# A change to a kernel

A Trainium2 kernel in raw Bass. Each change is traced through the code before it is run; then its result is given, and at the end why.

## The inputs

The reference program's inputs, by name, type and shape:

~~~text
L0_attn_hidden_states: float32 [4, 1024, 128]
L0_attn_W_in: float32 [512, 128]
L0_attn_W_out: float32 [128, 256]
L0_attn_conv_w_fwd: float32 [256, 4]
L0_attn_conv_b_fwd: float32 [256]
L0_attn_Wx_fwd: float32 [96, 256]
L0_attn_Wdt_fwd: float32 [256, 64]
L0_attn_bdt_fwd: float32 [256]
L0_attn_A_log_fwd: float32 [256, 16]
L0_attn_D_fwd: float32 [256]
L0_attn_conv_w_rev: float32 [256, 4]
L0_attn_conv_b_rev: float32 [256]
L0_attn_Wx_rev: float32 [96, 256]
L0_attn_Wdt_rev: float32 [256, 64]
L0_attn_bdt_rev: float32 [256]
L0_attn_A_log_rev: float32 [256, 16]
L0_attn_D_rev: float32 [256]
L0_ffn_weight: float32 [128, 128]
L0_ffn_ln_gamma: float32 [128]
L0_ffn_ln_beta: float32 [128]
~~~

## The kernel

This version passes the check below. Parts that the changes do not touch are left out, as marked.

~~~python
import concourse.bass as bass
from concourse import mybir
from contextlib import ExitStack
BATCH, SEQ, MODEL = 4, 1024, 128
INNER, STATES, TAPS, RANK = 256, 16, 4, 64
P = 128
DT = INNER // P
CHUNK = 512
CHUNKS = SEQ // CHUNK
TT = CHUNK // P
TILES = BATCH * SEQ // P
FWD, REV = 0, 1
# ... lines 13 to 24 stand in the diff
ADDED_AT = ((), (), ()) + ((0,), (1, 2)) + tuple((n - 2,) for n in range(5, STATES))
EXPS_AHEAD = 1
B_AHEAD = 3
DA_BANKS = 3
# ... lines 29 to 40 left out
def build(nc, h, w_in, w_out, conv_w_f, conv_b_f, wx_f, wdt_f, bdt_f, alog_f, d_f,
# ... lines 42 to 49 left out
    with ExitStack() as ctx:
        def sb(name, shape, dt=f32):
            return ctx.enter_context(nc.sbuf_tensor(name, shape, dt))
        def pb(name, shape):
            return ctx.enter_context(nc.psum_tensor(name, shape, f32))
        def sem(name):
# ... lines 56 to 67 stand in the diff
        d_col = sb("d_col", [P, 2, DT])
        neg_a = sb("neg_a", [P, 2, DT, STATES])
        gamma_col = sb("gamma_col", [P, 1])
        beta_col = sb("beta_col", [P, 1])
        w_raw = sb("w_raw", [P, P])
# ... lines 73 to 81 stand in the diff
        dtx = sb("dtx", [P, 2, DT, CHUNK])
        bc_parts = sb("bc_parts", [P, 2, CHUNK], bf16)
        x_dbl = sb("x_dbl", [P, CHUNK])
# ... lines 85 to 108 left out
        x1 = sb("x1", [P, TILES, P])
        xn_t = sb("xn_t", [P, TILES * P])
        part_max = sb("part_max", [P, TILES // TT])
        half = sb("half", [P, TILES])
        tiny = sb("tiny", [P, 16])
        w_in_raw = ch[:, 0, :, :].rearrange("p a t -> p (a t)")[:, 0:4 * P].rearrange("p (q m) -> p q m", q=4)
        w_out_raw = ch[:, 1, 0, 0:INNER]
# ... lines 116 to 123 left out
        y_ps = pb("y_ps", [P, DT, CHUNK])
        da_ps = pb("da_ps", [P, DA_BANKS, CHUNK])
# ... lines 126 to 133 stand in the diff
         rstd1_ready, bias1_ready, x1_ready, x1_kept, mv2_ready, rstd2_ready, bias2_ready, xn_ready, xn_ps, xn_sb, max_ready, all_max,
# ... lines 135 to 142 stand in the diff
             "rstd1_ready bias1_ready x1_ready x1_kept mv2_ready rstd2_ready bias2_ready xn_ready xn_ps xn_sb max_ready all_max "
             "w_sum w_sum_all wq_ready bias_last_ready clipped out_ps z_ready mv_last_ready "
# ... lines 145 to 148 left out
        def following(b, s):
            return (b, s + 1) if s + 1 < NG else (b + 1, 0)
        def prepares(prepare, b, s, n, last):
            nxt = following(b, s)
            if not (last and s == NG - 1):
                for stage, step in LATER_STAGES.items():
                    if step == n:
                        prepare(*nxt, stage)
            if not (last and s >= NG - 2):
                for stage, step in FIRST_STAGES.items():
                    if step == n:
                        prepare(*following(*nxt), stage)
# ... lines 161 to 172 left out
            return slice(c * CHUNK, (c + 1) * CHUNK)
        def in_scan_order(ap, s):
# ... lines 175 to 182 stand in the diff
        def last_column(s):
            return CHUNK - 1 if GROUPS[s][0] == FWD else 0
        @block.sync
        def _(sp):
            sp.dma_start(h_in[:], h_tiles[0]).then_inc(h_in_ready, 16)
            sp.dma_start(w_in_raw, w_in.rearrange("(q p) m -> p q m", p=P)).then_inc(w_in_in, 16)
# ... lines 189 to 192 left out
            def load_conv(g, loaded):
                cw, cb = directions[g][:2]
                sp.dma_start(conv_w[:, g], cw.rearrange("(a p) k -> p a k", p=P)).then_inc(loaded, 16)
                per_channel(conv_b[:, g], cb).then_inc(loaded, 16)
# ... lines 197 to 217 left out
            def store_rows(b, s):
                sp.wait_ge(x_dbl_sb, NG * b + s + 1)
                sp.dma_start(bc_rows[s], x_dbl[0:2 * STATES, :]).then_inc(rows_stored, 16)
# ... lines 221 to 231 left out
            def batch(b, first, last):
                for s in range(NG):
                    if s == 0 and not last:
                        sp.wait_ge(ht_ps, CHUNKS * (b + 1))
                        sp.dma_start(h_in[:], tokens_of(b + 1)).then_inc(h_in_ready, 16)
                    if s == 2:
                        if not first:
                            sp.wait_ge(resid_ready, CHUNKS * b)
                        sp.dma_start(h_res[:], tokens_of(b)).then_inc(h_res_ready, 16)
                    load_c(b, s, POOL_C[s][0])
                    for n in range(STATES):
# ... lines 243 to 245 left out
                        if n == ROWS_AT and not (last and s == NG - 1):
                            store_rows(*following(b, s))
# ... lines 248 to 255 left out
        def _(pool):
            nc.gpsimd.memset(ident[:], 0.0).then_inc(ident_zero, 1)
            pool.wait_ge(ident_zero, 1)
# ... lines 259 to 266 stand in the diff
            nc.gpsimd.memset(half[:], -0.5).then_inc(half_ready, 1)
            pool.wait_ge(half_ready, 1)
            def times_b(b, s, n):
# ... lines 270 to 273 left out
                if not (isinstance(group, int) and group == 0 and n < RING):
                    pool.wait_ge(scanned, DT * (STATES * group + n - RING + 1))
                nc.gpsimd.tensor_tensor(dbx[:, n % RING], dtx[:, s % 2],
                                        b_ring[:, n % RING, :].unsqueeze(1).to_broadcast([P, DT, CHUNK]),
                                        ALU.mult).then_inc(dbx_ready, 1)
            def times_c(b, s, n):
# ... lines 280 to 283 left out
                if not (isinstance(group, int) and group == 0 and n < RING):
                    pool.wait_ge(summed, STATES * group + n - RING + 1)
                nc.gpsimd.tensor_tensor(ch[:, n % RING], hs[:, n % RING],
                                        c_ring[:, slot, :].unsqueeze(1).to_broadcast([P, DT, CHUNK]),
                                        ALU.mult).then_inc(ch_pool, 1)
            def inverse_deviation(e, mv, mv_ready, rstd, rstd_ready, eps):
                pool.wait_ge(mv_ready, 2 * (e + 1))
                nc.gpsimd.tensor_tensor(rstd[:], mv[:, :, 1], half[:, 0:TT], ALU.pow).then_inc(rstd_ready, 1)
            def batch(b, first, last):
                for s in range(NG):
                    for n in range(STATES):
                        if first and s == 1 and n == 0:
                            pool.wait_ge(w_sum, 1)
                            nc.gpsimd.partition_all_reduce(tiny[:, 1:2], tiny[:, 0:1], P, REDUCE.add).then_inc(w_sum_all, 1)
# ... lines 298 to 317 left out
            for c in range(BATCH):
                pool.wait_ge(mv_last_ready, 2 * (c + 1))
                t = slice(c * TILES // BATCH, (c + 1) * TILES // BATCH)
                nc.gpsimd.tensor_tensor(rstd_last[:, t], mv_last[:, t, 1], half[:, t],
                                        ALU.pow).then_inc(rstd_last_ready, 1)
        @block.scalar
        def _(act):
            nc.scalar.preload_act_table_set(SILU)
# ... lines 326 to 339 stand in the diff
                    act.wait_ge(g_ready, CHUNKS * b)
                act.wait_ge(z_ps, DT * CHUNKS * b + j + 1)
                nc.scalar.copy(silu_z[:, a, c * CHUNK:(c + 1) * CHUNK], pre[:]).then_inc(z_raw, 1)
            def prepare(b, s, stage):
                q = NG * b + s
# ... lines 345 to 366 stand in the diff
                    if not zero:
                        act.wait_ge(u_ps, 2 * q)
                        act.wait_ge(bc_rest_ready, q)
                        act.wait_ge(rows_stored, 16 * q)
                    nc.scalar.copy(x_dbl[:], pre[:]).then_inc(x_dbl_sb, 1)
                    if not (isinstance(q, int) and q < 2):
                        act.wait_ge(c_ps_ready, vector_c(b, s - 1) if s else vector_c(b - 1, NG - 1))
                    nc.scalar.copy(bc_parts[0:64, par], pre[0:64, :]).then_inc(bc_hi, 1)
                if stage == "middle":
                    act.wait_ge(bc_rest_ready, q + 1)
                    nc.scalar.copy(bc_parts[32:64, par], bc_rest[32:64, :]).then_inc(bc_mid, 1)
                if stage in ("take u0", "take u1"):
                    a = int(stage[-1])
# ... lines 380 to 386 stand in the diff
                    act.wait_ge(u_taken, 4 * (q + 1))
                    nc.scalar.activation(sp_e[:], sp_e[:], ACT.Exp, scale=-1.0).then_inc(sp_e_ready, 1)
                if stage == "square":
                    act.wait_ge(sp_e_ready, q + 1)
                    nc.scalar.activation(sp_s[:], sp_e[:], ACT.Square, bias=minus_three_quarters[:]).then_inc(sp_square, 1)
                if stage == "ln":
                    nc.scalar.activation(sp_l[:], sp_e[:], ACT.Ln, bias=above_one[:]).then_inc(sp_l_ready, 1)
            def silu_of_z(b, c):
                act.wait_ge(z_raw, DT * CHUNKS * (b + 1))
                part = silu_z[:, :, c * CHUNK:(c + 1) * CHUNK]
                nc.scalar.activation(part, part, ACT.Silu).then_inc(silu_z_ready, 1)
            def keep_state(b, s, n):
                act.wait_ge(scanned, DT * (STATES * (NG * b + s) + n + 1))
                nc.scalar.copy(carry[:, :, n:n + 1],
                               hs[:, n % RING, :, last_column(s):last_column(s) + 1]).then_inc(carried, 1)
            def normalise(b_e, h_e):
                e = 2 * b_e + h_e
                act.wait_ge(bias1_ready, e + 1)
                for j in range(TT):
                    nc.scalar.activation(xn[:, j, :], resid[:, j, :], ACT.Identity, scale=rstd1[:, j:j + 1],
                                         bias=bias1[:, j:j + 1]).then_inc(x1_ready, 1)
            def normalise_again(b_e, h_e):
# ... lines 409 to 411 left out
                for j in range(TT):
                    nc.scalar.activation(xn[:, j, :], xn[:, j, :], ACT.Identity, scale=rstd2[:, j:j + 1],
                                         bias=bias2[:, j:j + 1]).then_inc(xn_ready, 1)
            def keep_x1(b_e, h_e):
# ... lines 416 to 419 left out
                nc.scalar.copy(dst, xn[:]).then_inc(x1_kept, 1)
            def norm_out(b_e, h_e):
# ... lines 422 to 425 left out
                nc.scalar.activation(dst, pre[:], ACT.Identity,
                                     scale=gamma_col[:], bias=beta_col[:]).then_inc(xn_sb, 1)
            def batch(b, first, last):
                for s in range(NG):
# ... lines 430 to 433 left out
                    for n in range(STATES):
# ... lines 435 to 437 left out
                        if n == FIRST_STAGES["silu"]:
                            last_half += EXPS_AHEAD
                        if n == FIRST_STAGES["silu"] + 1:
                            first_half += EXPS_AHEAD
                        for half in range(first_half, last_half + 1):
                            state, a = divmod(half, DT)
                            if half >= DA_BANKS:
                                act.wait_ge(scanned, DT * STATES * group + half - DA_BANKS + 1)
                            elif not (first and s == 0):
                                same_bank = max(k for k in range(DT * STATES) if k % DA_BANKS == half)
                                act.wait_ge(scanned, DT * STATES * (group - 1) + same_bank + 1)
                            nc.scalar.activation(da_ps[:, half % DA_BANKS, :], dt[:, s % 2, a, :], ACT.Exp,
                                                 scale=neg_a[:, g, a, state:state + 1]).then_inc(da_ready, 1)
                        if n >= 2 and s in (0, 2):
                            keep_state(b, s, n - 2)
                        elif n < 2 and s in (1, 3):
                            keep_state(b, s - 1, n - 2 + STATES)
                        if n == CLOSING["save"] and s == 1:
                            act.wait_ge(summed, STATES * group)
                            nc.scalar.copy(y_fwd[:], y_ps[:]).then_inc(y_saved, 1)
# ... lines 458 to 471 stand in the diff
                                normalise(of, h_e)
                            if n == CLOSING["scale2"]:
                                normalise_again(of, h_e)
                            if n == CLOSING["keep"]:
# ... lines 476 to 505 stand in the diff
            act.wait_ge(cols_in, 16 * 5)
            batches(act, batch)
# ... lines 508 to 512 left out
            for c in range(BATCH):
                act.wait_ge(bias_last_ready, c + 1)
                for m in range(per * c, per * (c + 1)):
                    ins = nc.scalar.activation(z_last[:, m, :], z_last[:, m, :], ACT.Identity,
                                               scale=rstd_last[:, m:m + 1], bias=bias_last[:, m:m + 1])
                ins.then_inc(final_ready, 1)
        @block.vector
        def _(dve):
            small = [0]
            def chained(ins):
                small[0] += 1
                ins.then_inc(small_dve, 1)
                dve.wait_ge(small_dve, small[0])
            dve.wait_ge(ident_ready, 1)
            chained(nc.vector.tensor_tensor(xn[:, 0, 0:32], ident[:, 0:32], ident[:, 32:64], ALU.add))
# ... lines 528 to 542 stand in the diff
                nc.vector.tensor_copy(wx_rev_t[:].rearrange("p a m -> p (a m)"), pre[:, 0:DT * P]).then_inc(weights_sb, 1)
            def constants():
                dve.wait_ge(a_exp, 1)
                nc.vector.tensor_scalar(neg_a[:], neg_a[:], -1.0, None, ALU.mult).then_inc(a_ready, 1)
                for g in range(2):
                    for a in range(DT):
                        nc.vector.tensor_scalar(diag_d[:, g, a, :], ident[:], d_col[:, g, a:a + 1], None,
                                                ALU.mult).then_inc(diag_ready, 1)
            def quantise_weight():
                dve.wait_ge(w_sum_all, 1)
                chained(nc.vector.tensor_scalar(tiny[:, 2:3], tiny[:, 1:2], 1.0 / (P * P), None, ALU.mult))
                chained(nc.vector.tensor_scalar(tiny[:, 3:4], tiny[:, 2:3], QUANT_EPS, None, ALU.add))
                chained(nc.vector.reciprocal(tiny[:, 3:4], tiny[:, 3:4]))
                chained(nc.vector.tensor_scalar(w_q[:], w_raw[:], tiny[:, 3:4], ROUND, ALU.mult, ALU.add))
                chained(nc.vector.tensor_scalar(w_q[:], w_q[:], ROUND, 1.0, ALU.subtract, ALU.min))
                nc.vector.tensor_scalar(w_q[:], w_q[:], -1.0, None, ALU.max).then_inc(wq_ready, 1)
            def prepare(b, s, stage):
# ... lines 560 to 575 stand in the diff
                    nc.vector.tensor_tensor(bc_rest[:], x_dbl[0:64, :], bc_parts[0:64, par],
                                            ALU.subtract).then_inc(bc_rest_ready, 1)
                if stage == "third":
                    dve.wait_ge(bc_mid, q + 1)
                    nc.vector.tensor_tensor(bc_parts[64:96, par], bc_rest[32:64, :], bc_parts[32:64, par],
                                            ALU.subtract).then_inc(bc_ready, 1)
                if stage == "series":
                    dve.wait_ge(sp_square, q + 1)
                    nc.vector.scalar_tensor_tensor(sp_s[:], sp_s[:], 39.0 / 16.0, sp_e[:],
                                                   ALU.add, ALU.mult).then_inc(sp_cube, 1)
                if stage == "min":
                    dve.wait_ge(sp_cube, q + 1)
                    dve.wait_ge(sp_l_ready, q + 1)
                    nc.vector.scalar_tensor_tensor(sp_s[:], sp_l[:], 3.0, sp_s[:],
                                                   ALU.mult, ALU.min).then_inc(sp_min, 1)
                if stage == "dt":
                    dve.wait_ge(sp_min, q + 1)
                    if not (isinstance(q, int) and q < 2):
                        dve.wait_ge(da_ready, DT * STATES * (q - 1))
                    nc.vector.scalar_tensor_tensor(dt[:, par], sp_s[:], 1.0 / 3.0, sp_r[:],
                                                   ALU.mult, ALU.add).then_inc(dt_ready, 1)
                if stage == "dtx":
                    dve.wait_ge(dt_ready, q + 1)
                    dve.wait_ge(xs_ready, q + 1)
                    if not (isinstance(q, int) and q < 2):
                        dve.wait_ge(dbx_ready, STATES * (q - 1))
                    nc.vector.tensor_tensor(dtx[:, par], dt[:, par], xs[:, par], ALU.mult).then_inc(dtx_ready, 1)
            def times_c(b, s, n):
# ... lines 604 to 608 left out
                nc.vector.tensor_tensor(ch[:, n % RING], hs[:, n % RING],
                                        c_ps[:, vector_c(0, s, n) % C_BANKS, :].unsqueeze(1).to_broadcast([P, DT, CHUNK]),
                                        ALU.mult).then_inc(ch_vector, 1)
# ... lines 612 to 623 left out
            def aggregate(mv, mv_ready):
                for j in range(TT):
                    ins = nc.vector.bn_aggr(mv[:, j, :], stats[:, j, :])
# ... lines 627 to 669 left out
            def batch(b, first, last):
                for s in range(NG):
# ... lines 672 to 674 left out
                    for n in range(STATES):
# ... lines 676 to 681 left out
                        for a in range(DT):
# ... lines 683 to 701 left out
                            nc.vector.tensor_tensor_scan(in_scan_order(hs[:, n % RING, a, :], s),
                                                         in_scan_order(da_ps[:, da_bank(n, a), :], s),
                                                         in_scan_order(dbx[:, n % RING, a, :], s),
                                                         initial, ALU.mult, ALU.add).then_inc(scanned, 1)
# ... lines 706 to 713 left out
                        if not (first and s == 0 and n == 0):
# ... lines 715 to 718 left out
                        if n == CLOSING["gate"] and s == 0 and not first:
# ... lines 720 to 722 left out
                        if s == 0 and not first:
# ... lines 724 to 726 left out
                        if n == CLOSING["largest"] and s == 0 and not first:
                            largest(b - 1, 1)
# ... lines 729 to 747 stand in the diff
            gate(BATCH - 1, 3)
            for n in range(STATES):
# ... lines 750 to 755 left out
            gamma, inverse, scale_in, scale_out, scale, limit, minus_limit = (tiny[:, k:k + 1] for k in range(5, 12))
# ... lines 757 to 759 left out
            nc.vector.tensor_scalar(limit, gamma, (QB - QUANT_EPS) / QB, None, ALU.mult).then_inc(small_dve, 1)
            small[0] += 1
            chained(nc.vector.tensor_scalar(minus_limit, gamma, -(QB - QUANT_EPS) / QB, None, ALU.mult))
# ... lines 763 to 777 left out
            def last_sum(c):
                t0 = c * per
                for i in range(2):
# ... lines 781 to 783 left out
                    nc.vector.scalar_tensor_tensor(z_last[:, t, :].rearrange("p t m -> p (t m)"), last_bank(j),
                                                   scale, x1[:, t, :].rearrange("p t m -> p (t m)"),
                                                   ALU.mult, ALU.add).then_inc(z_ready, 1)
# ... lines 787 to 792 left out
                for m in range(per):
                    ins = nc.vector.bn_aggr(mv_last[:, t0 + m, :], stats_last[:, t0 + m, :])
                ins.then_inc(mv_last_ready, 1)
                dve.wait_ge(mv_last_ready, 2 * c + 1)
                nc.vector.tensor_scalar(mv_last[:, t0:t0 + per, 1], mv_last[:, t0:t0 + per, 1], LN1_EPS, None,
                                        ALU.add).then_inc(mv_last_ready, 1)
            def last_bias(c):
                t = slice(c * per, (c + 1) * per)
                dve.wait_ge(rstd_last_ready, c + 1)
                nc.vector.scalar_tensor_tensor(bias_last[:, t], mv_last[:, t, 0], -1.0, rstd_last[:, t],
                                               ALU.mult, ALU.mult).then_inc(bias_last_ready, 1)
# ... lines 804 to 807 left out
            last_bias(BATCH - 1)
# ... lines 809 to 818 stand in the diff
                pe.wait_ge(raw_zero, 1)
                for a in range(DT):
                    nc.tensor.transpose(y_ps[:, 1, a * P:(a + 1) * P], w_out_raw[:, a * P:(a + 1) * P], ident[:])
                    ins = nc.tensor.transpose(y_ps[:, 1, (2 + a) * P:(3 + a) * P], wx_raw[:, 0, a * P:(a + 1) * P], ident[:])
                ins.then_inc(weights_ps, 1)
                for g in range(2):
                    for a in range(DT):
# ... lines 826 to 832 stand in the diff
            def wx_half(g, a):
                return w_mix_t[:, 2 + a, :] if g == FWD else wx_rev_t[:, a, :]
            def transpose_h(b, c):
                if c == 0:
# ... lines 837 to 883 stand in the diff
                g, c = GROUPS[s]
                pe.wait_ge(xs_ready, NG * b + s + 1)
                if pre_before:
                    pe.wait_ge(*pre_before)
                for a in range(DT):
                    ins = nc.tensor.matmul(pre[:], wx_half(g, a), xs[:, s % 2, a, :], start=a == 0, stop=a == DT - 1)
                ins.then_inc(x_dbl_ps, 1)
            def make_u(b, s, a):
                q = NG * b + s
                bank = pre[:]
                if a == 0:
# ... lines 895 to 901 stand in the diff
            def broadcast_c(b, s, n):
                group, k = NG * b + s, vector_c(0, s, n)
                if n == 0:
                    pe.wait_ge(bc_ready, group + 1)
                if not (isinstance(b, int) and b == 0 and k < C_BANKS):
                    pe.wait_ge(ch_vector, NVC * b + k - C_BANKS + 1)
                nc.tensor.matmul(c_ps[:, k % C_BANKS, :], select[:, n, :], bc_parts[:, s % 2],
                                 start=True, stop=True).then_inc(c_ps_ready, 1)
            def add_state(b, s, n):
                wait_c_product(pe, b, s, n)
                for a in range(DT):
                    ins = nc.tensor.matmul(y_ps[:, a, :], ident[:], ch[:, n % RING, a, :], start=False,
                                           stop=n == STATES - 1 and s != 1)
                ins.then_inc(summed, 1)
            def start_sum(b, s, first):
                g, c = GROUPS[s]
                if s == 0 and first:
                    pe.wait_ge(weights_sb, 2)
                    pe.wait_ge(diag_ready, 4)
                elif s == 0:
                    pe.wait_ge(g_ready, CHUNKS * b)
                elif s == 1:
                    pe.wait_ge(y_saved, b + 1)
                elif s == 3:
                    pe.wait_ge(g_ready, CHUNKS * b + 1)
                for a in range(DT):
                    nc.tensor.matmul(y_ps[:, a, :], diag_d[:, g, a, :], xs[:, s % 2, a, :], start=s != 2, stop=False)
                    if s == 3:
                        nc.tensor.matmul(y_ps[:, a, :], ident[:], y_fwd[:, a, :], start=False, stop=False)
            def output_product(b, h_e, last):
                e = 2 * b + h_e
                pe.wait_ge(g_ready, e + 1)
                if h_e == 0 and last:
                    pe.wait_ge(u_taken, 4 * NG * BATCH)
                elif h_e == 0:
                    pe.wait_ge(u_taken, 4 * (NG * (b + 1) + 1))
                elif last:
                    pe.wait_ge(xn_sb, e)
                else:
                    pe.wait_ge(u_taken, 4 * (NG * (b + 1) + 2))
                for t in range(TT):
                    for a in range(DT):
                        ins = nc.tensor.matmul(pre[:, t * P:(t + 1) * P], gated[:, a, t * P:(t + 1) * P],
                                               w_mix_t[:, a, :], start=a == 0, stop=a == DT - 1)
                ins.then_inc(o_ps, 1)
            def transpose_norm(b, h_e):
                e = 2 * b + h_e
                pe.wait_ge(xn_ready, TT * (e + 1))
# ... lines 950 to 965 stand in the diff
                        if n not in POOL_C[s]:
                            broadcast_c(b, s, n)
                        if not (last and s == NG - 1):
# ... lines 969 to 976 stand in the diff
                                output_product(of, h_e, last and s == NG - 1)
                            if n == CLOSING["transpose"]:
                                transpose_norm(of, h_e)
# ... lines 980 to 993 stand in the diff
                            add_state(b, s - 1, n - 2 + STATES)
                        elif n < 2 and not first:
                            add_state(b - 1, NG - 1, n - 2 + STATES)
                        if n == CLOSING["start sum"]:
                            start_sum(b, s, first)
                        for m in ADDED_AT[n]:
# ... lines 1000 to 1021 stand in the diff
            add_state(BATCH - 1, NG - 1, STATES - 1)
# ... lines 1023 to 1026 left out
            for j in range(2 * BATCH):
                pe.wait_ge(clipped, j + 1)
                bank = last_bank(j)
                for t in range(TT):
                    k = (j * TT + t) * P
                    ins = nc.tensor.matmul(bank[:, t * P:(t + 1) * P], xn_t[:, k:k + P], w_q[:], start=True, stop=True)
                ins.then_inc(out_ps, 1)
# ... lines 1034 to 1051 left out
~~~

## The check

Each version is built for the chip and then run in the instruction-level simulator with its race detector on. The run must end, and the outputs must be finite and agree with the reference within bounds. A version can fail by a data race, a semaphore race, a deadlock, NaN or inf, wrong values, a read of memory that it has not written, or a refusal by the build. The simulator fills memory that was never written with NaN and refuses most reads of bytes that still belong to an earlier tile.

## Change 1, to the kernel above

~~~diff
--- before.py
+++ after.py
@@ -13,12 +13,14 @@
 GROUPS = ((FWD, 0), (FWD, 1), (REV, 1), (REV, 0))
 NG = len(GROUPS)
 RING = 4
-FIRST_STAGES = {"tap0": 10, "tap1": 11, "tap2": 11, "tap3": 13, "silu": 14, "x_dbl": 15}
+TRANSPOSE_REV, COPY_REV = (4, 5), (5, 6)
+FIRST_STAGES = {"silu": 14, "x_dbl": 15}
 LATER_STAGES = {"copy x_dbl": 0, "rest": 0, "u0": 1, "u1": 2, "take u0": 2, "middle": 3, "third": 3,
                 "take u1": 4, "exp": 5, "square": 7, "series": 6, "ln": 7, "min": 7, "dt": 8, "dtx": 12}
-CONVOLVE = (11, 12, 12, 11)
-PROJECTIONS = {"z0": 6, "z1": 8, "z2": 4, "z3": 7, "h0": 8, "h1": 10, "x0": 4, "x1": 5, "x2": 8, "x3": 9}
-PROJECTIONS_READ = {"z0": 8, "z1": 10, "z2": 6, "z3": 8, "h0": 11, "h1": 12, "x0": 6, "x1": 8, "x2": 10, "x3": 12}
+CONVOLVE = ((9, 10), (8, 10), (9, 11), (6, 8))
+CONVOLVE_READ = ((10, 12), (9, 12), (10, 13), (7, 10))
+PROJECTIONS = {"z0": 5, "z1": 7, "z2": 4, "z3": 6, "h0": 4, "h1": 6}
+PROJECTIONS_READ = {"z0": 6, "z1": 8, "z2": 5, "z3": 7, "h0": 5, "h1": 8}
 CLOSING = {"save": 3, "start sum": 3, "gate": 1, "output": 4, "residual": 5, "mean1": 6, "deviation1": 6,
            "bias1": 7, "scale1": 8, "statistics2": 8, "mean2": 9, "deviation2": 9, "keep": 9,
            "bias2": 10, "scale2": 11, "transpose": 12, "affine": 14, "largest": 14}
@@ -56,12 +58,13 @@
             return ctx.enter_context(nc.semaphore(name))
         ident = sb("ident", [P, P])
         select = sb("select", [P, STATES, P], bf16)
-        w_in_t = sb("w_in_t", [P, 2 * INNER])
+        w_z_t = sb("w_z_t", [P, INNER])
+        w_conv = sb("w_conv", [P, 2, TAPS, INNER])
+        w_scaled = sb("w_scaled", [P, 2, TAPS, DT, P])
         w_mix_t = sb("w_mix_t", [P, 4, P])
         wx_rev_t = sb("wx_rev_t", [P, DT, P])
         wdt_t = sb("wdt_t", [P, 2, DT, P])
         diag_d = sb("diag_d", [P, 2, DT, P])
-        diag_conv = sb("diag_conv", [P, 2, TAPS, P])
         conv_w = sb("conv_w", [P, 2, DT, TAPS])
         conv_b = sb("conv_b", [P, 2, DT])
         bdt = sb("bdt", [P, 2, DT])
@@ -73,9 +76,8 @@
         w_q = sb("w_q", [P, P])
         h_in = sb("h_in", [P, SEQ // P, P])
         h_res = sb("h_res", [P, SEQ // P, P])
-        h_t = sb("h_t", [P, SEQ])
         PAD = TAPS - 1
-        x_pad = sb("x_pad", [P, DT, PAD + SEQ + PAD])
+        h_t = sb("h_t", [P, PAD + SEQ + PAD])
         silu_z = sb("silu_z", [P, DT, SEQ])
         xs = sb("xs", [P, 2, DT, CHUNK])
         dt = sb("dt", [P, 2, DT, CHUNK])
@@ -126,8 +128,8 @@
         c_ps = pb("c_ps", [P, 2, CHUNK])
         pre = pb("pre", [P, CHUNK])
         (w_in_in, conv_in, weights_in, dt_cols_in, cols_in, ident_zero, ident_ready, pads_ready, raw_zero, half_ready, small_dve, select_ready, weights_ps,
-         weights_sb, a_exp, a_ready, diag_ready, h_in_ready, h_res_ready, ht_ps, ht_sb, x_ps, x_sb, z_ps,
-         z_raw, silu_z_ready, diag_conv_ready, conv_ps, conv_sb, tap0, conv, xs_ready, x_dbl_ps, x_dbl_sb, bc_hi, bc_rest_ready, bc_mid, bc_ready,
+         weights_sb, a_exp, a_ready, diag_ready, h_in_ready, h_res_ready, ht_ps, ht_sb, z_ps,
+         z_raw, silu_z_ready, scaled_ready, w_conv_ps, w_conv_sb, conv_ps, conv_sb, xs_ready, x_dbl_ps, x_dbl_sb, bc_hi, bc_rest_ready, bc_mid, bc_ready,
          u_ps, u_taken, sp_e_ready, sp_l_ready, sp_square, sp_cube, sp_min, dt_ready, dtx_ready,
          rows_stored, dbx_ready, da_ready, scanned, carried, c_ps_ready, ch_vector,
          ch_pool, summed, y_saved, g_ready, o_ps, resid_ready, stats_ready, mv1_ready,
@@ -135,8 +137,8 @@
          w_sum, w_sum_all, wq_ready, bias_last_ready, clipped, out_ps, z_ready, mv_last_ready,
          rstd_last_ready, final_ready, stored) = [sem(n) for n in (
              "w_in_in conv_in weights_in dt_cols_in cols_in ident_zero ident_ready pads_ready raw_zero half_ready small_dve select_ready weights_ps "
-             "weights_sb a_exp a_ready diag_ready h_in_ready h_res_ready ht_ps ht_sb x_ps x_sb z_ps "
-             "z_raw silu_z_ready diag_conv_ready conv_ps conv_sb tap0 conv xs_ready x_dbl_ps x_dbl_sb bc_hi bc_rest_ready bc_mid bc_ready "
+             "weights_sb a_exp a_ready diag_ready h_in_ready h_res_ready ht_ps ht_sb z_ps "
+             "z_raw silu_z_ready scaled_ready w_conv_ps w_conv_sb conv_ps conv_sb xs_ready x_dbl_ps x_dbl_sb bc_hi bc_rest_ready bc_mid bc_ready "
              "u_ps u_taken sp_e_ready sp_l_ready sp_square sp_cube sp_min dt_ready dtx_ready "
              "rows_stored dbx_ready da_ready scanned carried c_ps_ready ch_vector "
              "ch_pool summed y_saved g_ready o_ps resid_ready stats_ready mv1_ready "
@@ -175,8 +177,6 @@
             return ap if GROUPS[s][0] == FWD else ap[:, ::-1]
         def da_bank(n, a):
             return (DT * n + a) % DA_BANKS
-        def first_x_bank(j):
-            return (da_ps[:, 0, :], da_ps[:, 1, :], c_ps[:, 0, :], c_ps[:, 1, :])[j]
         def last_bank(j):
             return (c_ps[:, 0, :], c_ps[:, 1, :], y_ps[:, 0, :], y_ps[:, 1, :],
                     da_ps[:, 0, :], da_ps[:, 1, :], da_ps[:, 2, :], pre[:])[j]
@@ -259,8 +259,8 @@
             nc.gpsimd.affine_select(out=ident[:], in_=ident[:], compare_op=ALU.not_equal, fill=1.0, base=0,
                                     pattern=[[-1, P]], channel_multiplier=1).then_inc(ident_ready, 1)
             nc.gpsimd.memset(wdt_raw[:, :, :, 0:RANK], 0.0).then_inc(raw_zero, 1)
-            nc.gpsimd.memset(x_pad[:, :, 0:PAD], 0.0).then_inc(pads_ready, 1)
-            nc.gpsimd.memset(x_pad[:, :, PAD + SEQ:], 0.0).then_inc(pads_ready, 1)
+            nc.gpsimd.memset(h_t[:, 0:PAD], 0.0).then_inc(pads_ready, 1)
+            nc.gpsimd.memset(h_t[:, PAD + SEQ:], 0.0).then_inc(pads_ready, 1)
             nc.gpsimd.memset(bc_parts[:], 0.0).then_inc(pads_ready, 1)
             nc.gpsimd.memset(above_one[:], 1.0 + 2.0 ** -23).then_inc(pads_ready, 1)
             nc.gpsimd.memset(minus_three_quarters[:], -0.75).then_inc(pads_ready, 1)
@@ -326,14 +326,11 @@
             def copy_ht(b, c):
                 act.wait_ge(ht_ps, CHUNKS * b + c + 1)
                 bank = c_ps[:, c, :] if isinstance(b, int) and b == 0 else pre[:]
-                nc.scalar.copy(h_t[:, c * CHUNK:(c + 1) * CHUNK], bank).then_inc(ht_sb, 1)
-            def copy_x(b, j):
-                c, a = divmod(j, DT)
-                if j == 0 and not (isinstance(b, int) and b == 0):
-                    act.wait_ge(conv, (TAPS - 1) * NG * b)
-                act.wait_ge(x_ps, DT * CHUNKS * b + j + 1)
-                bank = first_x_bank(j) if isinstance(b, int) and b == 0 else pre[:]
-                nc.scalar.copy(x_pad[:, a, PAD + c * CHUNK:PAD + (c + 1) * CHUNK], bank).then_inc(x_sb, 1)
+                nc.scalar.copy(h_t[:, PAD + c * CHUNK:PAD + (c + 1) * CHUNK], bank).then_inc(ht_sb, 1)
+            def copy_w_conv(g, half):
+                act.wait_ge(w_conv_ps, 2 * g + half + 1)
+                bank = y_ps[:, half, :] if g == FWD else pre[:]
+                nc.scalar.copy(w_conv[:, g, 2 * half:2 * half + 2, :].rearrange("p k e -> p (k e)"), bank).then_inc(w_conv_sb, 1)
             def copy_z(b, j):
                 a, c = divmod(j, CHUNKS)
                 if j == 0 and not (isinstance(b, int) and b == 0):
@@ -345,22 +342,15 @@
                 g, c = GROUPS[s]
                 par = s % 2
                 zero = isinstance(q, int) and q == 0
-                if stage == "tap0":
-                    act.wait_ge(x_sb, DT * (CHUNKS * b + (1 if s == 0 else CHUNKS)))
-                    if zero:
-                        act.wait_ge(pads_ready, 5)
-                    if not (isinstance(q, int) and q < 2):
+                if stage in ("take conv0", "take conv1"):
+                    a = int(stage[-1])
+                    act.wait_ge(conv_ps, DT * q + a + 1)
+                    if a == 0 and not (isinstance(q, int) and q < 2):
                         act.wait_ge(summed, STATES * (q - 2) + 1)
                         act.wait_ge(dtx_ready, q - 1)
-                    at = c * CHUNK + (0 if g == FWD else 2 * PAD)
-                    nc.scalar.activation(xs[:, par, 1, :], x_pad[:, 1, at:at + CHUNK], ACT.Identity,
-                                         scale=conv_w[:, g, 1, 0:1], bias=conv_b[:, g, 1:2]).then_inc(tap0, 1)
-                if stage == "take conv":
-                    act.wait_ge(conv_ps, q + 1)
-                    nc.scalar.activation(xs[:, par, 0, :], pre[:], ACT.Identity, bias=conv_b[:, g, 0:1]).then_inc(conv_sb, 1)
+                    nc.scalar.activation(xs[:, par, a, :], pre[:], ACT.Identity, bias=conv_b[:, g, a:a + 1]).then_inc(conv_sb, 1)
                 if stage == "silu":
-                    act.wait_ge(conv_sb, q + 1)
-                    act.wait_ge(conv, (TAPS - 1) * (q + 1))
+                    act.wait_ge(conv_sb, DT * (q + 1))
                     nc.scalar.activation(xs[:, par], xs[:, par], ACT.Silu).then_inc(xs_ready, 1)
                 if stage == "copy x_dbl":
                     act.wait_ge(x_dbl_ps, q + 1)
@@ -380,7 +370,7 @@
                     act.wait_ge(u_ps, 2 * q + a + 1)
                     if not zero and a == 0:
                         act.wait_ge(dt_ready, q)
-                    u = first_x_bank(3) if zero and a else pre[:]
+                    u = c_ps[:, 1, :] if zero and a else pre[:]
                     nc.scalar.activation(sp_e[:, a], u, ACT.Abs, bias=bdt[:, g, a:a + 1]).then_inc(u_taken, 1)
                     nc.scalar.activation(sp_r[:, a], u, ACT.Relu, bias=bdt[:, g, a:a + 1]).then_inc(u_taken, 1)
                 if stage == "exp":
@@ -458,14 +448,10 @@
                         for j in range(DT * CHUNKS):
                             if n == PROJECTIONS_READ[f"z{j}"] and s == j // 2:
                                 copy_z(b, j)
-                        if s == 1 and not last:
+                        if s == 2 and not last:
                             for c in range(CHUNKS):
                                 if n == PROJECTIONS_READ[f"h{c}"]:
                                     copy_ht(b + 1, c)
-                        if s == 2 and not last:
-                            for j in range(DT * CHUNKS):
-                                if n == PROJECTIONS_READ[f"x{j}"]:
-                                    copy_x(b + 1, j)
                         if s == NG - 1 or (s == 0 and not first):
                             of, h_e = (b, 0) if s else (b - 1, 1)
                             if n == CLOSING["scale1"]:
@@ -476,30 +462,30 @@
                                 keep_x1(of, h_e)
                             if n == CLOSING["affine"]:
                                 norm_out(of, h_e)
-                        if n == CONVOLVE[s] + 2 and not (last and s >= NG - 2):
-                            prepare(*following(*following(b, s)), "take conv")
+                        if first and s == 0 and n in COPY_REV:
+                            copy_w_conv(REV, COPY_REV.index(n))
+                        for a in range(DT):
+                            if n == CONVOLVE_READ[s][a] and not (last and s >= NG - 2):
+                                prepare(*following(*following(b, s)), f"take conv{a}")
                         prepares(prepare, b, s, n, last)
                         if n == FIRST_STAGES["silu"]:
                             if s in (1, 2):
                                 silu_of_z(b, 2 - s)
                             nc.scalar.preload_act_table_set(EXP_LN)
             copy_ht(0, 0)
-            copy_x(0, 0)
-            copy_x(0, 1)
+            copy_w_conv(FWD, 0)
+            copy_ht(0, 1)
             act.wait_ge(conv_in, 16 * 2)
-            prepare(0, 0, "tap0")
-            prepare(0, 0, "take conv")
-            copy_ht(0, 1)
+            prepare(0, 0, "take conv0")
+            prepare(0, 0, "take conv1")
             prepare(0, 0, "silu")
             nc.scalar.preload_act_table_set(EXP_LN)
-            copy_x(0, 2)
-            copy_x(0, 3)
-            prepare(0, 1, "tap0")
             act.wait_ge(dt_cols_in, 16 * 6)
             for stage in LATER_STAGES:
                 prepare(0, 0, stage)
             nc.scalar.activation(neg_a[:], neg_a[:], ACT.Exp).then_inc(a_exp, 1)
-            prepare(0, 1, "take conv")
+            prepare(0, 1, "take conv0")
+            prepare(0, 1, "take conv1")
             prepare(0, 1, "silu")
             nc.scalar.preload_act_table_set(EXP_LN)
             act.wait_ge(a_ready, 1)
@@ -528,15 +514,21 @@
             chained(nc.vector.tensor_tensor(xn[:, 0, 0:32], xn[:, 0, 0:32], ident[:, 64:96], ALU.add))
             nc.vector.tensor_copy(select[:], xn[:, 0, STATES:2 * STATES].unsqueeze(2).to_broadcast([P, STATES, P])
                                   ).then_inc(select_ready, 1)
-            dve.wait_ge(weights_ps, 1)
-            nc.vector.tensor_copy(w_in_t[:], y_ps[:, 0, :]).then_inc(weights_sb, 1)
-            def make_diag_conv(g):
+            def scale_w_in(g):
                 for k in range(TAPS):
-                    nc.vector.tensor_scalar(diag_conv[:, g, k, :], ident[:], conv_w[:, g, 0, k:k + 1], None,
-                                            ALU.mult).then_inc(diag_conv_ready, 1)
+                    for a in range(DT):
+                        ins = nc.vector.tensor_scalar(w_scaled[:, g, k, a, :], w_in_raw[:, a, :], conv_w[:, g, a, k:k + 1], None,
+                                                      ALU.mult)
+                    if k % 2:
+                        ins.then_inc(scaled_ready, 1)
+            dve.wait_ge(w_in_in, 16)
             dve.wait_ge(conv_in, 16 * 2)
-            make_diag_conv(FWD)
+            scale_w_in(FWD)
+            dve.wait_ge(w_conv_ps, 2)
+            nc.vector.tensor_copy(w_conv[:, FWD, 2:4, :].rearrange("p k e -> p (k e)"), y_ps[:, 1, :]).then_inc(w_conv_sb, 1)
             def copy_weights():
+                dve.wait_ge(weights_ps, 1)
+                nc.vector.tensor_copy(w_z_t[:], c_ps[:, 0, 0:INNER]).then_inc(weights_sb, 1)
                 dve.wait_ge(weights_ps, 4)
                 nc.vector.tensor_copy(w_mix_t[:].rearrange("p a m -> p (a m)"), y_ps[:, 1, :]).then_inc(weights_sb, 1)
                 nc.vector.tensor_copy(wdt_t[:].rearrange("p g a m -> p (g a m)"), da_ps[:, 2, :]).then_inc(weights_sb, 1)
@@ -560,16 +552,6 @@
                 q = NG * b + s
                 g, c = GROUPS[s]
                 par = s % 2
-                if stage in ("tap1", "tap2", "tap3"):
-                    k = int(stage[-1])
-                    if k == 1:
-                        dve.wait_ge(tap0, q + 1)
-                    else:
-                        dve.wait_ge(conv, (TAPS - 1) * q + k - 1)
-                    at = c * CHUNK + (k if g == FWD else 2 * PAD - k)
-                    nc.vector.scalar_tensor_tensor(xs[:, par, 1, :], x_pad[:, 1, at:at + CHUNK],
-                                                   conv_w[:, g, 1, k:k + 1], xs[:, par, 1, :],
-                                                   ALU.mult, ALU.add).then_inc(conv, 1)
                 if stage == "rest":
                     dve.wait_ge(x_dbl_sb, q + 1)
                     dve.wait_ge(bc_hi, q + 1)
@@ -729,19 +711,14 @@
                         prepares(prepare, b, s, n, last)
                         if first and s == 1 and n == 4:
                             quantise_weight()
-            for stage in ("tap1", "tap2", "tap3"):
-                prepare(0, 0, stage)
             copy_weights()
-            prepare(0, 1, "tap1")
             prepare(0, 0, "rest")
-            prepare(0, 1, "tap2")
             prepare(0, 0, "third")
-            prepare(0, 1, "tap3")
             for stage in ("series", "min", "dt", "dtx"):
                 prepare(0, 0, stage)
             constants()
             dve.wait_ge(cols_in, 16 * 5)
-            make_diag_conv(REV)
+            scale_w_in(REV)
             nc.vector.tensor_reduce(tiny[:, 0:1], w_raw[:], X, ALU.add, apply_absolute_value=True).then_inc(w_sum, 1)
             batches(dve, batch)
             times_c(BATCH - 1, NG - 1, STATES - 1)
@@ -809,10 +786,18 @@
         @block.tensor
         def _(pe):
             pe.wait_ge(ident_ready, 1)
-            def transpose_w_in():
-                pe.wait_ge(w_in_in, 16)
-                for q in range(4):
-                    ins = nc.tensor.transpose(y_ps[:, 0, q * P:(q + 1) * P], w_in_raw[:, q, :], ident[:])
+            def transpose_scaled(g, half):
+                pe.wait_ge(scaled_ready, 2 * g + half + 1)
+                bank = y_ps[:, half, :] if g == FWD else pre[:]
+                for k in range(2 * half, 2 * half + 2):
+                    for a in range(DT):
+                        at = ((k % 2) * DT + a) * P
+                        ins = nc.tensor.transpose(bank[:, at:at + P], w_scaled[:, g, k, a, :], ident[:])
+                ins.then_inc(w_conv_ps, 1)
+            def transpose_w_z():
+                pe.wait_ge(ht_sb, 2)
+                for q in range(DT):
+                    ins = nc.tensor.transpose(c_ps[:, 0, q * P:(q + 1) * P], w_in_raw[:, DT + q, :], ident[:])
                 ins.then_inc(weights_ps, 1)
             def transpose_weights():
                 pe.wait_ge(weights_in, 16 * 9)
@@ -826,7 +811,7 @@
                         k = DT * g + a
                         ins = nc.tensor.transpose(da_ps[:, 2, k * P:(k + 1) * P], wdt_raw[:, g, a, :], ident[:])
                 ins.then_inc(weights_ps, 1)
-                pe.wait_ge(conv_sb, 1)
+                pe.wait_ge(conv_sb, 2)
                 for a in range(DT):
                     ins = nc.tensor.transpose(pre[:, a * P:(a + 1) * P], wx_raw[:, 1, a * P:(a + 1) * P], ident[:])
                 ins.then_inc(weights_ps, 1)
@@ -837,47 +822,37 @@
                     pe.wait_ge(h_in_ready, 16 * (b + 1))
                     if not (isinstance(b, int) and b == 0):
                         pe.wait_ge(z_raw, DT * CHUNKS * b)
+                        pe.wait_ge(u_taken, 4 * (NG * b))
                 elif not (isinstance(b, int) and b == 0):
                     pe.wait_ge(ht_sb, CHUNKS * b + c)
                 bank = c_ps[:, c, :] if isinstance(b, int) and b == 0 else pre[:]
                 for t in range(TT):
                     ins = nc.tensor.transpose(bank[:, t * P:(t + 1) * P], h_in[:, c * TT + t, :], ident[:])
                 ins.then_inc(ht_ps, 1)
-            def project_x(b, j):
-                c, a = divmod(j, DT)
-                bank = pre[:]
-                if isinstance(b, int) and b == 0:
-                    pe.wait_ge(ht_sb, c + 1)
-                    bank = first_x_bank(j)
-                elif j == 0:
-                    pe.wait_ge(ht_sb, CHUNKS * (b + 1))
-                    pe.wait_ge(u_taken, 4 * NG * b)
-                else:
-                    pe.wait_ge(x_sb, DT * CHUNKS * b + j)
-                nc.tensor.matmul(bank, w_in_t[:, a * P:(a + 1) * P], h_t[:, c * CHUNK:(c + 1) * CHUNK],
-                                 start=True, stop=True).then_inc(x_ps, 1)
             def project_z(b, j, first=False):
                 a, c = divmod(j, CHUNKS)
                 if j == 0 and first:
-                    pe.wait_ge(u_taken, 4 * 2)
+                    pe.wait_ge(w_conv_sb, 4)
                 elif j == 0:
                     pe.wait_ge(resid_ready, CHUNKS * b)
                 elif j == 2:
                     pe.wait_ge(u_taken, 4 * (NG * b + 3))
                 else:
                     pe.wait_ge(z_raw, DT * CHUNKS * b + j)
-                nc.tensor.matmul(pre[:], w_in_t[:, INNER + a * P:INNER + (a + 1) * P],
-                                 h_t[:, c * CHUNK:(c + 1) * CHUNK], start=True, stop=True).then_inc(z_ps, 1)
-            def convolve(b, s, pre_before):
+                nc.tensor.matmul(pre[:], w_z_t[:, a * P:(a + 1) * P],
+                                 h_t[:, PAD + c * CHUNK:PAD + (c + 1) * CHUNK], start=True, stop=True).then_inc(z_ps, 1)
+            def convolve(b, s, a, pre_before):
                 g, c = GROUPS[s]
                 q = NG * b + s
-                pe.wait_ge(x_sb, DT * (CHUNKS * b + (1 if s == 0 else CHUNKS)))
-                pe.wait_ge(diag_conv_ready, TAPS * (g + 1))
-                if pre_before:
+                if a == 0:
+                    pe.wait_ge(ht_sb, CHUNKS * (b + 1))
+                    pe.wait_ge(w_conv_sb, 2 * (g + 1))
                     pe.wait_ge(*pre_before)
+                else:
+                    pe.wait_ge(conv_sb, DT * q + 1)
                 for k in range(TAPS):
                     at = c * CHUNK + (k if g == FWD else 2 * PAD - k)
-                    ins = nc.tensor.matmul(pre[:], diag_conv[:, g, k, :], x_pad[:, 0, at:at + CHUNK],
+                    ins = nc.tensor.matmul(pre[:], w_conv[:, g, k, a * P:(a + 1) * P], h_t[:, at:at + CHUNK],
                                            start=k == 0, stop=k == TAPS - 1)
                 ins.then_inc(conv_ps, 1)
             def make_x_dbl(b, s, pre_before=None):
@@ -895,7 +870,7 @@
                     pe.wait_ge(x_dbl_sb, q + 1)
                     pe.wait_ge(bc_hi, q + 1)
                 elif isinstance(q, int) and q == 0:
-                    bank = first_x_bank(3)
+                    bank = c_ps[:, 1, :]
                 else:
                     pe.wait_ge(u_taken, 4 * q + 2)
                 nc.tensor.matmul(bank, wdt_t[:, GROUPS[s][0], a, :], x_dbl[:], start=True, stop=True).then_inc(u_ps, 1)
@@ -950,16 +925,15 @@
                 if isinstance(b, int) and b == BATCH - 1:
                     pe.wait_ge(resid_ready, e + 1)
                 elif h_e == 0:
-                    pe.wait_ge(conv_sb, NG * (b + 1) + 2)
+                    pe.wait_ge(conv_sb, DT * (NG * (b + 1) + 2))
                 else:
-                    pe.wait_ge(conv_sb, NG * (b + 1) + 3)
+                    pe.wait_ge(conv_sb, DT * (NG * (b + 1) + 3))
                 for t in range(TT):
                     ins = nc.tensor.transpose(pre[:, t * P:(t + 1) * P], xn[:, t, :], ident[:])
                 ins.then_inc(xn_ps, 1)
             def batch(b, first, last):
-                before_conv = ((z_raw, DT * CHUNKS * b + 2),
-                               (ht_sb, CHUNKS * (b + 2)) if not last else (z_raw, DT * CHUNKS * (b + 1)),
-                               (x_sb, DT * CHUNKS * (b + 2)), (resid_ready, 2 * b + 1))
+                before_conv = ((z_raw, DT * CHUNKS * b + 2), (z_raw, DT * CHUNKS * (b + 1)),
+                               (ht_sb, CHUNKS * (b + 2)), (resid_ready, 2 * b + 1))
                 before_x_dbl = ((xn_sb, 2 * b) if not first else None, None, None, (xn_sb, 2 * b + 1))
                 for s in range(NG):
                     for n in range(STATES):
@@ -969,8 +943,13 @@
                             for a in range(DT):
                                 if n == LATER_STAGES[f"u{a}"]:
                                     make_u(*following(b, s), a)
-                        if n == CONVOLVE[s] and not (last and s >= NG - 2):
-                            convolve(*following(*following(b, s)), before_conv[s])
+                        if first and s == 0 and n in TRANSPOSE_REV:
+                            half = TRANSPOSE_REV.index(n)
+                            pe.wait_ge(*((w_conv_sb, 2 + half) if half else (u_taken, 4 * 2)))
+                            transpose_scaled(REV, half)
+                        for a in range(DT):
+                            if n == CONVOLVE[s][a] and not (last and s >= NG - 2):
+                                convolve(*following(*following(b, s)), a, before_conv[s])
                         if s == NG - 1 or (s == 0 and not first):
                             of, h_e = (b, 0) if s else (b - 1, 1)
                             if n == CLOSING["output"]:
@@ -980,14 +959,10 @@
                         for j in range(DT * CHUNKS):
                             if n == PROJECTIONS[f"z{j}"] and s == j // 2:
                                 project_z(b, j, first)
-                        if s == 1 and not last:
+                        if s == 2 and not last:
                             for c in range(CHUNKS):
                                 if n == PROJECTIONS[f"h{c}"]:
                                     transpose_h(b + 1, c)
-                        if s == 2 and not last:
-                            for j in range(DT * CHUNKS):
-                                if n == PROJECTIONS[f"x{j}"]:
-                                    project_x(b + 1, j)
                         if n == FIRST_STAGES["x_dbl"] and not (last and s >= NG - 2):
                             make_x_dbl(*following(*following(b, s)), before_x_dbl[s])
                         if n < 2 and s:
@@ -1000,22 +975,19 @@
                             add_state(b, s, m)
             transpose_h(0, 0)
             transpose_h(0, 1)
-            transpose_w_in()
-            pe.wait_ge(weights_sb, 1)
-            project_x(0, 0)
-            project_x(0, 1)
-            convolve(0, 0, (pads_ready, 5))
+            transpose_scaled(FWD, 0)
+            transpose_scaled(FWD, 1)
+            transpose_w_z()
+            convolve(0, 0, 0, (pads_ready, 5))
+            convolve(0, 0, 1, None)
             transpose_weights()
-            project_x(0, 2)
-            project_x(0, 3)
             pe.wait_ge(weights_sb, 4)
             pe.wait_ge(select_ready, 1)
             make_x_dbl(0, 0, (weights_sb, 4))
             make_u(0, 0, 0)
-            pe.wait_ge(x_sb, DT * CHUNKS)
             make_u(0, 0, 1)
-            pe.wait_ge(select_ready, 1)
-            convolve(0, 1, (u_taken, 4))
+            convolve(0, 1, 0, (u_taken, 4))
+            convolve(0, 1, 1, None)
             make_x_dbl(0, 1)
             batches(pe, batch)
             add_state(BATCH - 1, NG - 1, STATES - 2)
~~~

### Trace

1. Hunks in order.
- Constants: `tap0..3` leave `FIRST_STAGES`. `TRANSPOSE_REV, COPY_REV = (4, 5), (5, 6)` is new. `CONVOLVE`, `CONVOLVE_READ`, `PROJECTIONS` and `PROJECTIONS_READ` get new steps (z0 is projected at 5, read at 6).
- SBUF: `w_in_t`, `diag_conv`, `x_pad` go; `w_z_t`, `w_conv`, `w_scaled` come; `h_t` gains pads.
- Semaphores: `x_ps`, `x_sb`, `diag_conv_ready`, `tap0`, `conv` go; `scaled_ready`, `w_conv_ps`, `w_conv_sb` come.
- Pool: the pad memsets move to `h_t`.
- ACT: `copy_ht` is offset, `copy_w_conv` is new, `take conv0/1` read `pre`; the batch loop and prologue are reordered.
- DVE: `scale_w_in` replaces the diagonals, y_ps bank 1 is copied to `w_conv`, `w_z_t` is copied from c_ps bank 0, the taps go.
- PE: `transpose_scaled`, `transpose_w_z`, a two-half `convolve`, new waits in `project_z`, `transpose_h`, `transpose_norm` and the batch loop.

2. Space. Per partition, removed: 2048 (`w_in_t`) + 4096 (`diag_conv`) + 8240 (`x_pad`) = 14384 bytes. Added: 1024 + 8192 + 8192 + 24 (`h_t` growth) = 17432. Growth is 3048 bytes. The full total is not printed, so nothing is concluded from it.

3. Prologue, weights. Does PE read `w_scaled` before it is whole? DVE waits `w_in_in` 16 and `conv_in` 32, then issues eight scalings; k=1,a=1 and k=3,a=1 carry `scaled_ready`. The Trainium skill's PSUM page gives VectorE a strict FIFO queue with increments on completion, so value 1 covers k=0,1. PE waits 1, transposes into y_ps bank 0; waits 2, then bank 1. Each bank takes 4 × 128 fp32 columns, exactly 2 KiB.

4. Who empties those banks? ACT `copy_w_conv(FWD, 0)` waits `w_conv_ps` 1 and reads bank 0; DVE waits 2 and reads bank 1. Both increment `w_conv_sb`. `convolve(0, 0, 0, ...)` waits `w_conv_sb` 2, which needs both, so the shared semaphore is unambiguous there. `transpose_weights` rewrites y_ps bank 1 later on PE, behind that wait.

5. `transpose_w_z` has no `w_in_in` wait of its own. PE has already met `scaled_ready` 2, which DVE posts after `dve.wait_ge(w_in_in, 16)`, so the bytes are landed. It overwrites c_ps bank 0 after `pe.wait_ge(ht_sb, 2)`, hence after both h copies. DVE then copies 256 columns on `weights_ps` 1; `pe.wait_ge(weights_sb, 4)` precedes any `broadcast_c`.

6. First convolutions: `conv_ps` reaches 1, ACT `take conv0` gives `conv_sb` 1, PE half 1 waits `DT * q + 1` = 1, ACT gives 2. `transpose_weights` reuses `pre` after `conv_sb` 2. For q=1: PE waits `u_taken` 4, then `conv_sb` 3; ACT waits `conv_ps` 3 and 4, then silu at `conv_sb` 4. ACT has finished the LATER stages of group 0 by then, so the counts close.

7. `scale_w_in(REV)` reads `w_in_raw`, which is `ch[:, 0]`, just before `batches(dve, batch)`. Could Pool overwrite it through `times_c`? The waits of Pool's `times_c` (lines 280 to 283) are left out. Its input `hs` is produced by DVE scans issued after the scaling; the deciding wait cannot be read.

8. Batch 0, s=0 on PE, by n. At n=1,2 `make_u` for group 1 uses `pre`. At n=4, half 0 waits `u_taken` 8, then `transpose_scaled(REV, 0)` needs `scaled_ready` 3, given before DVE's batches; `w_conv_ps` becomes 3. ACT `take u1` sits at its n=4, so 8 arrives.

9. At PE n=5, half 1 waits `w_conv_sb` 2+1 = 3. ACT n=5 runs `copy_w_conv(REV, 0)` (`COPY_REV.index(5)` = 0), which waits `w_conv_ps` 3 and raises `w_conv_sb` to 3. PE then transposes half 1 into `pre`; `w_conv_ps` becomes 4. So far this proceeds.

10. Still at PE n=5: `PROJECTIONS["z0"]` = 5 and s = 0 = 0//2, so `project_z(0, 0, True)` runs. It executes `pe.wait_ge(w_conv_sb, 4)`. PE's stream stops there until a fourth increment.

11. Who gives the fourth? Increments of `w_conv_sb` are: ACT FWD half 0, DVE FWD half 1, ACT REV half 0, ACT REV half 1. The last is on ACT at n = 6, since `COPY_REV.index(6)` = 1. What precedes it in ACT's body for n=6? The z loop stands above: `if n == PROJECTIONS_READ[f"z{j}"] and s == j // 2: copy_z(b, j)`. `PROJECTIONS_READ["z0"]` is 6, so `copy_z(0, 0)` runs first, and only lower, after the closing branches, comes `if first and s == 0 and n in COPY_REV: copy_w_conv(...)`.

12. `copy_z(0, 0)` executes `act.wait_ge(z_ps, DT * CHUNKS * b + j + 1)`, that is `z_ps` ≥ 1. `z_ps` is incremented only by the matmul in `project_z`, and the first is the one behind PE's wait of step 10. Thus ACT waits for `z_ps` 1 before it can issue the copy that makes `w_conv_sb` 4, and PE waits for `w_conv_sb` 4 before the matmul that makes `z_ps` 1.

13. Is there another path? DVE's only `w_conv_sb` increment is in its prologue. The old wait for z0 was `u_taken` 8, which had no such loop. Could ACT reach n=6 with `w_conv_sb` already 4? No, n=5 runs only index 0. Could ACT's sequencer skip past the wait? The Trainium skill's overview gives each engine its own instruction stream with one program counter, and ScalarE's queue is strict FIFO, so the later copy stays behind it.

14. Does ACT reach n=6, or does something stop it earlier? Its exponentials wait on scans of states a step or two back, and DVE's products then need `summed` of state n − 4. PE has issued `add_state` 0 at n=3 and 1, 2 at n=4 before stopping. Either way the cycle is not avoided.

15. Remaining places, briefly. `transpose_h(b+1, 0)` at s=2 n=4 waits `z_raw` 4 of the batch being run and `u_taken` through group s=3 of that batch, whose `take u1` is also at n=4 on ACT; ACT's `copy_ht` read is at 5, after it. For s=1, z2 is projected at 4 after `u_taken` for three groups, and read at 5. Neither repeats the inversion. For later batches z0 waits `resid_ready`, so the cycle belongs to the first batch, which always runs.

16. Weighing: the prologue's buffers are ordered by steps 3 to 6, and the one unread wait in step 7 is only a possibility. The PE and ACT cycle of steps 10 to 12 holds on every schedule, in group 0 at n=5/6. The forecast is a hang: PE on `w_conv_sb` 4, ACT on `z_ps` 1, the other engines running dry behind them.

Verdict before the run: it deadlocks (chance of passing: 3 in 100).

### Result

The version deadlocked.

~~~text
DeadlockException: Deadlock detected!
simulate(): machine quiescent with 54 timeline(s) still parked — deadlock:
  core 0 I-113: parked on SemWait { wait: SyncWait { sync_type: semaphore, id: 146, ant_name: Some("dbx_ready"), wait_mode: sem_ge_imm, wait_value: Some(12), wait_reg: None }, receive_overhead_ns: 0 }
  core 0 I-1972: parked on SemWait { wait: SyncWait { sync_type: semaphore, id: 121, ant_name: Some("z_ps"), wait_mode: sem_ge_imm, wait_value: Some(1), wait_reg: None }, receive_overhead_ns: 8 }
  core 0 I-4059: parked on SemWait { wait: SyncWait { sync_type: semaphore, id: 140, ant_name: Some("sp_square"), wait_mode: sem_ge_imm, wait_value: Some(2), wait_reg: None }, receive_overhead_ns: 7 }
[cut]
~~~

## Trying a fix

Steps 10 to 12 found it: I-1972, parked on `z_ps` for 1, is ACT's `copy_z(0, 0)`, placed ahead of the copy that brings `w_conv_sb` to PE's 4. That copy must come first; PE's wait protects `pre` and must stay. The message is cut.

~~~diff
--- before.py
+++ after.py
@@ -446,4 +446,6 @@
                             act.wait_ge(summed, STATES * group)
                             nc.scalar.copy(y_fwd[:], y_ps[:]).then_inc(y_saved, 1)
+                        if first and s == 0 and n in COPY_REV:
+                            copy_w_conv(REV, COPY_REV.index(n))
                         for j in range(DT * CHUNKS):
                             if n == PROJECTIONS_READ[f"z{j}"] and s == j // 2:
@@ -463,6 +465,4 @@
                             if n == CLOSING["affine"]:
                                 norm_out(of, h_e)
-                        if first and s == 0 and n in COPY_REV:
-                            copy_w_conv(REV, COPY_REV.index(n))
                         for a in range(DT):
                             if n == CONVOLVE_READ[s][a] and not (last and s >= NG - 2):
~~~

At n=6 ACT now waits `w_conv_ps` 4, already posted by PE before its wait, and then raises `w_conv_sb` to 4. PE can project z0 and ACT can read it. No count or allocation changes. Later uses of `pre` appear to alternate properly between write and read. The remaining risk is a race or a second wait cycle in left-out lines, such as reuse of `w_in_raw` through `ch`. Chance of passing: 77 in 100.

The patched version passed the check.

The run confirms that moving `copy_w_conv(REV, ...)` above the z loop cures the hang; the patched version was not run on a chip. PE's `w_conv_sb` wait and the whole change stay. The patch adds no wait and only exchanges the order of two ACT copies in that step, and the other printed z reads need no such mending. The pass reports no fault over `w_in_raw`, but does not show the left-out Pool wait.

## Why change 1 failed

A wait may stand only where its release can be reached without the work behind that wait. The rule comes from the code's per-engine order and the Trainium skill's overview, by which each engine runs its own stream and synchronises through semaphores. In the earlier kernel the first `project_z` waited for `u_taken` 8, which ACT supplies at n = 4, ahead of its first z read. A chip would hang too (not run).

The trace in hindsight. Steps 10 to 12 decided it, and the message confirms the ACT half. It also settles the question of step 14: ACT got as far as its z read.

Recounted: 2 + 1 = 3 increments of `w_conv_sb` before ACT n = 6, and the growth of 3048 bytes stands. Step 14 states DVE's need for `summed` without the printed wait, since the body of DVE's `times_c` is partly left out.

Step 7's doubt about `w_in_raw` in `ch` rests on a left-out Pool wait. The patched version keeps those bytes and that scaling, and its run reported no fault there; the wait itself stays unread.

To carry over. When a wait on one engine is released by work on another engine, list what that other engine runs before the release, in the same step and in earlier ones. Check that none of it waits, directly or through a third engine, on what the first engine issues after its wait.
